# A change to a kernel

A Trainium2 kernel in raw Bass. Each change is traced through the code before it is run; then its result is given, and at the end why.

## The inputs

From the reference program:

~~~python
kernel_name = 'mk_adj_preln_d2_adj_128_7fbbe4'
~~~

The reference program's inputs, by name, type and shape:

~~~text
x: float32 [16, 1024, 128]
adj: float32 [16, 1024, 1024]
nodemask: int32 [16, 1024]
L0_gnn_W0: float32 [128, 128]
L0_gnn_b0: float32 [128]
L0_gnn_W1: float32 [128, 128]
L0_gnn_b1: float32 [128]
L0_gnn_W2: float32 [128, 128]
L0_gnn_b2: float32 [128]
L1_gnn_Wr1: float32 [128, 128]
L1_gnn_Wx1: float32 [128, 128]
L1_gnn_b1: float32 [128]
L1_gnn_g1: float32 [128]
L1_gnn_be1: float32 [128]
L1_gnn_Wr2: float32 [128, 128]
L1_gnn_Wx2: float32 [128, 128]
L1_gnn_b2: float32 [128]
L1_gnn_g2: float32 [128]
L1_gnn_be2: float32 [128]
L1_gnn_Wr3: float32 [128, 128]
L1_gnn_Wx3: float32 [128, 128]
L1_gnn_b3: float32 [128]
L1_gnn_g3: float32 [128]
L1_gnn_be3: float32 [128]
L1_gnn_Wl: float32 [384, 128]
L1_gnn_bl: float32 [128]
~~~

## The kernel

This version passes the check below. Parts that the changes do not touch are left out, as marked.

~~~python
from contextlib import ExitStack
import numpy as np
import concourse.bass as bass
from concourse import mybir
F32 = mybir.dt.float32
F32R = mybir.dt.float32r
F16 = mybir.dt.float16
BF16 = mybir.dt.bfloat16
FP8 = mybir.dt.float8e4
U8 = mybir.dt.uint8
I32 = mybir.dt.int32
ALU = mybir.AluOpType
ACT = mybir.ActivationFunctionType
AXX = mybir.AxisListType.X
G = 16
N = 1024
D = 128
NK = 8
MAGIC = 8388608.0
ONE8 = 56.0
ROUNDS = [2, 3, 4, 6, 6, 3, 3, 8]
Q = 4
ENGINES = ("pe", "act", "dve", "pool", "sp")
class Lane:
    def __init__(self, sem):
        self.sem, self.count, self.todo, self.seen = sem, 0, [], {}
class Phase:
    def __init__(self, nc, ctx, name, sems=None):
        self.nc, self.ctx, self.name = nc, ctx, name
        self.sems = {} if sems is None else sems
        self.lanes = {e: Lane(self.sem(e)) for e in ENGINES}
        self.chans = []
    def sem(self, name):
        if name not in self.sems:
            self.sems[name] = self.ctx.enter_context(self.nc.semaphore(f"{self.name}_{name}"))
        return self.sems[name]
    def sb(self, name, shape, dt=F32):
        return self.ctx.enter_context(self.nc.sbuf_tensor(f"{self.name}_{name}", shape, dt))
    def ps(self, name, shape, dt=F32):
        return self.ctx.enter_context(self.nc.psum_tensor(f"{self.name}_{name}", shape, dt))
    def chan(self, name):
        c = [self.sem(name), 0]
        self.chans.append(c)
        return c
    def _put(self, e, fn, waits, sem, by):
        lane = self.lanes[e]
        need = {}
        for s, v in flat(waits):
            if lane.seen.get(s, 0) < v:
                need[s] = max(need.get(s, 0), v)
        lane.seen.update(need)
        lane.todo.append((list(need.items()), fn, sem, by))
    def op(self, e, fn, *waits, sig=True):
        lane = self.lanes[e]
        if sig:
            lane.count += 1
        self._put(e, fn, waits, lane.sem if sig else None, 1)
        return (lane.sem, lane.count) if sig else None
    def pe(self, fn, *waits, sig=True):
        return self.op("pe", fn, *waits, sig=sig)
    def act(self, fn, *waits):
        return self.op("act", fn, *waits)
    def dve(self, fn, *waits):
        return self.op("dve", fn, *waits)
    def pool(self, fn, *waits):
        return self.op("pool", fn, *waits)
    def dma(self, e, chan, out, in_, *waits):
        chan[1] += 16
        self._put(e, lambda q: q.dma_start(out, in_), waits, chan[0], 16)
        return (chan[0], chan[1])
    def run(self):
        for c in self.chans:
            if c[1]:
                self._put("sp", None, [(c[0], c[1])], None, 0)
        def play(e, eng):
            for need, fn, sem, by in self.lanes[e].todo:
                for s, v in need:
                    eng.wait_ge(s, v)
                if fn is not None:
                    ins = fn(eng)
                    if sem is not None:
                        ins.then_inc(sem, by)
        with self.nc.Block() as block:
            block.tensor(lambda eng: play("pe", eng))
            block.scalar(lambda eng: play("act", eng))
            block.vector(lambda eng: play("dve", eng))
            block.gpsimd(lambda eng: play("pool", eng))
            block.sync(lambda eng: play("sp", eng))
def flat(ws):
    for w in ws:
        if w is None:
            continue
        if isinstance(w, tuple) and len(w) == 2 and isinstance(w[1], int):
            yield w
        else:
            yield from flat(w)
class Buf:
    def __init__(self, t):
        self.t, self.free, self.ready = t, [], None
def bc(ap, n):
    return ap.unsqueeze(2).to_broadcast([ap.shape[0], ap.shape[1], n])
def blk(k):
    return slice(k * 128, k * 128 + 128)
def build(nc, A):
    with ExitStack() as top:
        def sb(name, shape, dt=F32):
            return top.enter_context(nc.sbuf_tensor(name, shape, dt))
        C = {}
# ... lines 109 to 114 left out
        C["zero1"] = sb("zero1", [128, 2], BF16)
        C["eps"] = sb("eps", [128, 1])
        C["mf"] = sb("mf", [128, 128])
        C["mv"] = sb("mv", [128, 128])
        C["flags"] = sb("flags", [128, 128])
        C["flag"] = sb("flag", [128, 1], I32)
        S = {}
        for n in ("x1", "z1", "z2", "ag1", "ag2", "ya"):
            S[n] = nc.dram_tensor(f"scr_{n}", [G, 128, N], F32, kind="Internal").ap()
        S["keep"] = nc.dram_tensor("scr_keep", [G, NK, 128, N], U8, kind="Internal").ap()
# ... lines 125 to 130 left out
        C["W"] = sb("W", [128, 12, 128])
        C["rows"] = sb("rows", [128, 10, 128])
        C["cols"] = sb("cols", [128, 6])
        C["rdeg"] = sb("rdeg", [128, G, NK])
# ... lines 135 to 144 left out
def setup(nc, A, C):
    with ExitStack() as ctx:
        P = Phase(nc, ctx, "s")
        mi = P.sb("mi", [128, 128], I32)
        ch = P.chan("c")
        m = P.dma("sp", ch, mi[:], A["mask"])
        a = P.dve(lambda e: e.tensor_copy(C["mf"][:], mi[:]), m)
        P.dve(lambda e: e.tensor_scalar(C["mv"][:], C["mf"][:], 0.0, None, ALU.not_equal), a)
        P.dve(lambda e: e.memset(C["eps"][:], 1e-5))
        P.dve(lambda e: e.memset(C["zero1"][:], 0.0))
        P.dve(lambda e: e.memset(C["flags"][:], 0.0))
# ... lines 156 to 158 left out
        i1 = P.pool(lambda e: e.affine_select(out=C["ident"][:], in_=C["ident"][:], compare_op=ALU.not_equal,
                                              fill=1.0, base=0, pattern=[[-1, 128]], channel_multiplier=1), i0)
        P.dve(lambda e: e.tensor_copy(C["ident8"][:], C["ident"][:], saturate=False), i1)
        z0 = P.pool(lambda e: e.memset(t[:, 0, :], 0.0))
        z1 = P.pool(lambda e: e.affine_select(out=t[:, 0, :], in_=t[:, 0, :], compare_op=ALU.is_ge,
                                              fill=1.0, base=0, pattern=[[-1, 128]], channel_multiplier=1), z0)
        P.dve(lambda e: e.tensor_copy(C["tri"][:], t[:, 0, :], saturate=False), z1)
        z2 = P.pool(lambda e: e.tensor_tensor(t[:, 1, :], t[:, 0, :], C["ident"][:], ALU.add), z1)
        u = P.dve(lambda e: e.memset(C["U2"][:], 1.0))
        P.dve(lambda e: e.tensor_scalar(C["U2"][:, 0:128], t[:, 1, :], 2.0, None, ALU.mult), z2, u)
        u = P.dve(lambda e: e.memset(C["UL"][:], 2.0))
        P.dve(lambda e: e.tensor_scalar(C["UL"][:, 0:128], t[:, 1, :], 2.0, None, ALU.mult), u)
        w = P.dve(lambda e: e.memset(C["two1"][:, 1:2], 1.0))
        P.dve(lambda e: e.memset(C["zero1"][:, 1:2], 1.0), w)
        P.run()
def weights(nc, A, C):
    with ExitStack() as ctx:
        P = Phase(nc, ctx, "w")
        ch = P.chan("c")
        P.dma("sp", ch, C["W"][:], A["W"])
        P.dma("sp", ch, C["rows"][:], A["rows"].partition_broadcast(128))
        P.dma("sp", ch, C["cols"][:], A["cols"])
        P.dve(lambda e: e.memset(C["onesf"][:], 1.0))
        P.dve(lambda e: e.tensor_tensor(C["mf2"][:], C["mf"][:], C["mf"][:], ALU.mult))
        P.run()
def col8(t, g):
    return t[:, g * NK:g * NK + NK]
class LayerNorm:
    def __init__(self, P, C):
        self.P, self.C = P, C
        self.st = P.sb("lnst", [128, NK, 6])
        self.mv = P.sb("lnmv", [128, NK, 2])
        self.sd = P.sb("lnsd", [128, NK])
        self.rs = P.sb("lnrs", [128, NK])
        self.last = None
    def __call__(self, x, out, xtok, outfree):
        P = self.P
        a = [P.dve(lambda e, k=k: e.bn_stats(self.st[:, k, :], x[:, k, :]), xtok) for k in range(NK)]
        b = [P.dve(lambda e, k=k: e.bn_aggr(self.mv[:, k, :], self.st[:, k, :]), a[k], self.last) for k in range(NK)]
        s = P.act(lambda e: e.activation(self.sd[:], self.mv[:, :, 1], ACT.Sqrt, bias=self.C["eps"][:, 0:1]), b)
        r = P.dve(lambda e: e.reciprocal(self.rs[:], self.sd[:]), s)
        t = [P.dve(lambda e, k=k: e.tensor_scalar(out[:, k, :], x[:, k, :], self.mv[:, k, 0:1], self.rs[:, k:k + 1],
                                                  ALU.subtract, ALU.mult), r, outfree) for k in range(NK)]
        self.last = t[-1]
        return t[-1]
class RowNorm:
    def __init__(self, P):
        self.P = P
        self.ss = P.sb("rnss", [128, NK])
        self.s2 = P.sb("rns2", [128, NK])
        self.s3 = P.sb("rns3", [128, NK])
        self.rn = P.sb("rnrn", [128, NK])
        self.ssfree, self.last = None, None
    def __call__(self, sq, h, htok, sqfree):
        P = self.P
        a = [P.act(lambda e, k=k: e.activation(sq[:, k, :], h[:, k, :], ACT.Square, accum_out=self.ss[:, k:k + 1]),
                   htok[k], sqfree, self.ssfree) for k in range(NK)]
        c = P.dve(lambda e: e.tensor_scalar(self.s2[:], self.ss[:], 1e-24, None, ALU.max), a)
        self.ssfree = c
        d = P.act(lambda e: e.activation(self.s3[:], self.s2[:], ACT.Sqrt), c)
        return P.dve(lambda e: e.reciprocal(self.rn[:], self.s3[:]), d, self.last), a
def layer0(nc, A, C, S):
    with ExitStack() as ctx:
        P = Phase(nc, ctx, "a")
        W, rows = P.sb("W", [128, 3, 128]), P.sb("rows", [128, 3, 128])
        adj = [Buf(P.sb(f"adj{i}", [128, NK, N])) for i in range(2)]
        adjch = [P.chan(f"adj{i}") for i in range(2)]
        xt, xch, xsch = Buf(P.sb("x", [128, NK, 128])), P.chan("x"), P.chan("xs")
        xlch = P.chan("xl")
        hT = [Buf(P.sb(f"hT{i}", [128, N])) for i in range(2)]
        Hr = [Buf(P.sb(f"Hr{i}", [128, NK, 128])) for i in range(2)]
        nh = [Buf(P.sb(f"nh{i}", [128, N], F32R)) for i in range(2)]
        nl = [Buf(P.sb(f"nl{i}", [128, N], F32R)) for i in range(2)]
        tmp = Buf(P.sb("tmp", [128, NK, 128]))
        ew = [Buf(P.sb(f"ew{i}", [128, 512])) for i in range(3)]
        acc = [Buf(P.ps(f"acc{i}", [128, 512])) for i in range(2)]
        cos = [Buf(P.ps(f"cos{i}", [128, 512])) for i in range(2)]
        pp = Buf(P.ps("pp", [128, NK, 128]))
        ln = LayerNorm(P, C)
        rn = RowNorm(P)
        dil = Dilation(P, C)
        ch = P.chan("w")
        P.dma("sp", ch, W[:], A["W"][:, 0:3, :])
        wtok = P.dma("sp", ch, rows[:], A["rows"][0:3, :].partition_broadcast(128))
        units = []
        for u in range(3 * G):
            pi, r = divmod(u, 6)
            units.append((2 * pi + r % 2, r // 2))
        adjtok, later = {}, {}
        def load_adj(g):
            b = adj[g % 2]
            adjtok[g] = P.dma("sp", adjch[g % 2], b.t[:], A["adjT"][g].rearrange("(k p) n -> p k n", p=128), b.free)
        def load_x(g):
            xt.ready = P.dma("sp", xch, flat2(xt.t), A["x"][g], xt.free)
        def transposes(src, tok):
            for k in range(NK):
                t = P.pe(lambda e, k=k: e.transpose(pp.t[:, k, :], src(k), C["ident"][:]), tok, pp.free,
                         sig=(k == NK - 1))
            return t
        def load_ln(g):
            tmp.ready = P.dma("sp", xlch, flat2(tmp.t), A["x"][g], tmp.free)
            tmp.free = []
        def prep_ln(g):
            t = ln(tmp.t, tmp.t, tmp.ready, None)
            def rest():
                tt = transposes(lambda k: tmp.t[:, k, :], t)
                tmp.free = [tt]
                h = hT[g % 2]
                ev = P.act(lambda e: e.activation(h.t[:], flat2(pp.t), ACT.Relu), tt, h.free)
                pp.free = [ev]
                h.ready = ev
            return rest
        def prep_h(u):
            g, i = units[u]
            h, H, n, m = hT[g % 2], Hr[g % 2], nh[g % 2], nl[g % 2]
            for k in range(NK):
                t = P.pe(lambda e, k=k: e.matmul(pp.t[:, k, :], h.t[:, blk(k)], W[:, i, :], start=True, stop=True),
                         h.ready, pp.free, wtok, sig=(k == NK - 1))
            h.free = [t]
            H.ready = P.dve(lambda e: e.tensor_tensor(
                H.t[:], pp.t[:], rows[:, i, :].unsqueeze(1).to_broadcast([128, NK, 128]), ALU.add), t, H.free, wtok)
            pp.free = [H.ready]
            r, b = rn(tmp.t, H.t, [H.ready] * NK, tmp.free)
            v = P.dve(lambda e: e.tensor_tensor(tmp.t[:], H.t[:], bc(rn.rn[:], 128), ALU.mult), r, H.ready, b)
            rn.last = v
            def rest():
                tt = transposes(lambda k: tmp.t[:, k, :], v)
                tmp.free = [tt]
                n.ready = P.act(lambda e: e.activation(n.t[:], flat2(pp.t), ACT.Copy), tt, n.free)
                m.ready = P.dve(lambda e: e.tensor_tensor(m.t[:], flat2(pp.t), n.t[:].bitcast(F32), ALU.subtract),
                                n.ready, m.free)
                pp.free = [m.ready]
            return rest
        def evac(u, j):
            g, i = units[u]
            h = hT[g % 2]
            f = ACT.Relu if i < 2 else ACT.Copy
            t = P.act(lambda e: e.activation(h.t[:, j * 512:j * 512 + 512], acc[j].t[:], f), acc[j].ready, h.free)
            acc[j].free = [t]
            h.ready = t
        def post(u):
            g, i = units[u]
            h = hT[g % 2]
            tt = transposes(lambda k: h.t[:, blk(k)], h.ready)
            h.free = [tt]
            s = P.dve(lambda e: e.tensor_tensor(xt.t[:], pp.t[:], xt.t[:], ALU.add), tt, xt.ready)
            pp.free = [s]
            xt.free = [P.dma("sp", xsch, S["x1"][g], flat2(xt.t), s)]
        def do_cos(u, k, j):
            g, i = units[u]
            n, m, a, c = nh[g % 2], nl[g % 2], adj[g % 2], cos[j]
            parts = [(n, n), (n, m), (m, n)]
            for x, (l, r) in enumerate(parts):
                t = P.pe(lambda e, l=l, r=r, x=x: e.matmul(c.t[:], l.t[:, blk(k)], r.t[:, j * 512:j * 512 + 512],
                                                           start=(x == 0), stop=(x == 2)),
                         n.ready, m.ready, c.free, sig=(x == 2))
            w = ew[(2 * (u * NK + k) + j) % 3]
            v = P.dve(lambda e: e.tensor_tensor(w.t[:], a.t[:, k, j * 512:j * 512 + 512], c.t[:], ALU.mult),
                      t, w.free, adjtok[g])
            c.free = [v]
            w.ready = v
            if k == NK - 1 and j == 1:
                n.free = m.free = [t]
                if i == 2:
                    a.free = [v]
        def do_agg(u, k, j):
            g, i = units[u]
            H, w = Hr[g % 2], ew[(2 * (u * NK + k) + j) % 3]
            t = P.pe(lambda e: e.matmul(acc[j].t[:], H.t[:, k, :], w.t[:], start=(k == 0), stop=(k == NK - 1)),
                     w.ready, H.ready, acc[j].free if k == 0 else None)
            w.free = [t]
            acc[j].ready = t
            if k == NK - 1 and j == 1:
                H.free = [t]
        load_ln(0)
        load_adj(0)
        load_adj(1)
        prep_ln(0)()
        prep_h(0)()
        fills = [(i, k, h, A["adjT"][i]) for k in range(NK) for i in range(Q) for h in range(2)]
        for f in fills[:2 * Q]:
            dil.fill(*f)
        fills = fills[2 * Q:]
        stages = dil.stages(A, S, fills)
        lead, total, done, late = 12, 6 * G * NK, 0, []
        steps = [(u, k) for u in range(3 * G) for k in range(NK)]
        def flush():
            while late:
                late.pop(0)()
        do_cos(0, 0, 0)
        do_cos(0, 0, 1)
        for s, (u, k) in enumerate(steps):
            ends = u >= 1 and units[u - 1][1] == 2
            g2, i2 = units[u + 1] if u + 1 < 3 * G else (None, None)
            g3, i3 = units[u + 2] if u + 2 < 3 * G else (None, None)
            for j in range(2):
                half, here = 2 * s + j, 2 * k + j
                if ends and here == 0:
                    load_x(units[u - 1][0])
                    if units[u - 1][0] + 2 < G:
                        load_adj(units[u - 1][0] + 2)
                if ends and here == 4:
                    post(u - 1)
                if i2 == 0:
                    if here == (0 if u == 0 else 1):
                        if u == 0:
                            load_ln(g2)
                        later["ln"] = prep_ln(g2)
                    if here == 6:
                        later["ln"]()
                    if here == 8:
                        later["h"] = prep_h(u + 1)
                    if here == 12:
                        later["h"]()
                elif i2 is not None:
                    if here == 3:
                        later["h"] = prep_h(u + 1)
                    if here == 9:
                        later["h"]()
                if i3 == 0 and here == 14:
                    load_ln(g3)
                if s + 1 < len(steps):
                    do_cos(*steps[s + 1], j)
                do_agg(u, k, j)
                flush()
                if k == NK - 1:
                    evac(u, j)
                if half < lead and fills:
                    dil.fill(*fills.pop(0))
                while done < len(stages) and done * (total - lead) < (half + 1 - lead) * len(stages):
                    late += stages[done]() or []
                    done += 1
        flush()
        load_x(units[-1][0])
        post(3 * G - 1)
        for f in stages[done:]:
            for piece in f() or []:
                piece()
        P.run()
class Dilation:
    def __init__(self, P, C):
        self.C = C
        self.AT = [Buf(P.sb(f"AT{i}", [128, NK, N], FP8)) for i in range(Q)]
        self.R = [Buf(P.sb(f"R{i}", [128, NK, N], FP8)) for i in range(Q)]
        self.ats = [Buf(P.sb(f"ats{i}", [128, 4, 128])) for i in range(2)]
        self.af = [Buf(P.sb(f"af{i}", [128, 512])) for i in range(3)]
        self.Ab = [Buf(P.sb(f"Ab{i}", [128, N], FP8)) for i in range(2 * Q)]
        self.Au = P.sb("Au", [128, 128], FP8)
        self.X = [P.sb(f"X{i}", [128, 128], FP8) for i in range(Q)]
        self.Sd = [[P.sb(f"Sd{i}{j}", [128, 128], FP8) for j in range(2)] for i in range(Q)]
        self.v8 = P.sb("v8", [128, 128], FP8)
        self.base = P.sb("base", [128, 2, 2, 2])
        self.cnt = P.sb("cnt", [128, 2, 2])
        self.b1 = P.sb("b1", [128, Q])
        self.vr = P.sb("vr", [128, Q, 128], F16)
        self.v = [Buf(P.sb(f"v{i}", [128, 512], F16)) for i in range(3)]
        self.kp = [Buf(P.sb(f"kp{i}", [128, N], FP8)) for i in range(2)]
        self.small = {n: P.sb(f"sm_{n}", [128, Q]) for n in ("t", "sf", "sc", "va", "h", "b", "c", "b2")}
        self.D = P.ps("D", [128, 2, 512])
        self.bank = [Buf(self.D[:, b, :]) for b in range(2)]
        self.attach(P)
    def attach(self, P):
        self.P = P
        self.atsch = [P.chan(f"ats{i}") for i in range(2)]
        self.afch = [P.chan(f"af{i}") for i in range(3)]
        self.kpch = [P.chan(f"kp{i}") for i in range(2)]
        for b in (*self.AT, *self.R, *self.ats, *self.af, *self.Ab, *self.v, *self.kp, *self.bank):
            b.free, b.ready = [], None
        self.nv = self.nb = self.nk = self.nf = 0
        self.smallfree, self.vrfree = [], []
        self.b1tok, self.b1free = None, [None] * Q
        self.attok = {}
        self.atfree = {}
        self.basetok = self.autok = self.v8tok = self.ruletok = None
        self.xtok, self.xfree = [None] * Q, [None] * Q
        self.sdtok = [[None, None] for _ in range(Q)]
        self.sdfree = [[None, None] for _ in range(Q)]
        self.ranktok = [None] * Q
        self.vrtok = [None] * Q
    def fill(self, i, k, h, src):
        P, AT, a = self.P, self.AT[i], self.ats[h]
        l = P.dma("sp", self.atsch[h], a.t[:], src[h * 512:h * 512 + 512, blk(k)].rearrange("(q p) n -> p q n", p=128), a.free)
        t = P.pool(lambda e: e.tensor_scalar(AT.t[:, 4 * h:4 * h + 4, blk(k)].bitcast(U8), a.t[:], 0.0, ONE8,
                                             ALU.is_gt, ALU.mult), l, self.atfree.get((i, k)))
        a.free = [t]
        self.attok[i, k] = t
    def rowload(self, i, k, j, src):
        b, f, h = self.Ab[Q * (k % 2) + i], self.nf % 3, slice(j * 512, j * 512 + 512)
        a = self.af[f]
        self.nf += 1
        l = self.P.dma("sp", self.afch[f], a.t[:], src[:, h], a.free)
        def sign():
            b.ready = self.P.act(lambda e: e.activation(b.t[:, h], a.t[:], ACT.Sign, saturate=False), l, b.free)
            a.free = [b.ready]
        return sign
    def rank(self, i):
        return self.D[:, i // 2, (i % 2) * 144:(i % 2) * 144 + 144]
    def count(self, i, src, *waits):
        b = self.bank[i // 2]
        t = self.P.pe(lambda e: e.matmul(self.rank(i)[:, 0:129], src, self.C["U2"][:, 0:129], start=True, stop=True),
                      waits, b.free)
        self.ranktok[i] = t
        return t
    def start(self, i, k):
        P, C = self.P, self.C
# ... lines 464 to 466 left out
        if k:
            low = P.dve(lambda e: e.tensor_tensor(AT.t[:, 0:k, blk(k)], AT.t[:, 0:k, blk(k)], R.t[:, 0:k, blk(k)],
                                                  ALU.is_gt, saturate=False), at, R.ready)
        self.attok[i, k] = [at, low]
        au = P.dve(lambda e: e.scalar_tensor_tensor(self.Au[:], ab.t[:, blk(k)], 0.0, C["tri"][:], ALU.max, ALU.mult,
                                                    saturate=False), ab.ready, self.autok)
        self.xtok[i] = self.autok = P.dve(lambda e: e.scalar_tensor_tensor(
            self.X[i][:], AT.t[:, k, blk(k)], 2.0, self.Au[:], ALU.mult, ALU.subtract, saturate=False), at, au, self.xfree[i])
        others = [q for q in range(NK) if q != k]
        def counts():
            for q in others:
                P.pe(lambda e, q=q: e.matmul(self.rank(i)[:, 132:134], AT.t[:, q, blk(k)],
                                             (C["two1"] if q < k else C["zero1"])[:], start=(q == others[0]),
                                             stop=(q == others[-1])),
                     low, at, self.bank[i // 2].free, sig=False)
            self.count(i, AT.t[:, k, blk(k)], at)
        return [counts]
    def rule(self, mv, first):
        P, C, s = self.P, self.C, self.small
        num, sf, flat4 = self.cnt, s["sf"], self.cnt[:].rearrange("p b i -> p (b i)")
        D = self.D[:, :, 0:288].rearrange("p b (i c) -> p b i c", c=144)
# ... lines 488 to 490 left out
        n = P.dve(lambda e: e.tensor_tensor(num[:], D[:, :, :, 128], self.base[:, :, :, 1], ALU.add), self.ranktok,
                  self.basetok, self.smallfree)
        a = P.dve(lambda e: e.tensor_scalar(s["t"][:], flat4, 0.5, 0.5, ALU.add, ALU.mult), n)
        c = P.dve(lambda e: e.scalar_tensor_tensor(s["sc"][:], flat4, 10.5, mv, ALU.is_gt, ALU.mult), n)
        d = P.dve(lambda e: e.scalar_tensor_tensor(s["va"][:], flat4, 1.5, mv, ALU.is_gt, ALU.mult), n)
        b = P.dve(lambda e: e.tensor_scalar(sf[:], s["t"][:], MAGIC, MAGIC, ALU.add, ALU.subtract), a)
        q = P.dve(lambda e: e.tensor_tensor(s["c"][:], s["sc"][:], base(0), ALU.mult), c)
        h = P.dve(lambda e: e.scalar_tensor_tensor(s["h"][:], s["sc"][:], -4.0, s["va"][:], ALU.mult, ALU.add), c, d)
        p = P.dve(lambda e: e.tensor_tensor(s["b"][:], sf[:], s["h"][:], ALU.mult), h, b)
        b2 = P.dve(lambda e: e.tensor_tensor(s["b2"][:], s["b"][:], s["c"][:], ALU.add), p, q)
        self.ruletok = [b2, p]
        self.smallfree = []
        self.bank[0].free, self.bank[1].free = [n], [n]
        for i in range(Q):
            t = P.act(lambda e, i=i: e.activation(self.vr[:, i, :], self.rank(i)[:, 0:128], ACT.Abs,
                                                  bias=s["b2"][:, i:i + 1], scale=s["sc"][:, i:i + 1]),
                      self.ranktok, n, self.ruletok, self.vrfree)
            self.vrtok[i] = t
            self.bank[i // 2].free.append(t)
            self.smallfree.append(t)
        self.vrfree = []
    def drop(self, r, last):
        P, s = self.P, self.small
        for i in range(Q):
            new = self.Sd[i][(r + 1) % 2]
            x = P.dve(lambda e, i=i, new=new: e.scalar_tensor_tensor(
                new[:], self.vr[:, i, :], s["sf"][:, i:i + 1], self.X[i][:], ALU.is_equal, ALU.is_lt, saturate=False),
                self.vrtok[i], self.xtok[i], self.sdfree[i][(r + 1) % 2])
            self.sdtok[i][(r + 1) % 2] = x
            self.xfree[i] = x
            self.vrfree.append(x)
            self.smallfree.append(x)
        def counts():
            for i in range(Q):
                self.sdfree[i][(r + 1) % 2] = self.count(i, self.Sd[i][(r + 1) % 2][:], self.sdtok[i][(r + 1) % 2])
        return [] if last else [counts]
    def settled(self, i, r, col):
        self.v8tok = self.P.dve(lambda e: e.scalar_tensor_tensor(
            self.v8[:], self.Sd[i][0][:], 1.0, self.Sd[i][1][:], ALU.mult, ALU.not_equal, accum_out=col, saturate=False),
            self.sdtok[i], self.v8tok)
    def wide(self, i, j, r):
        P, C, s, k = self.P, self.C, self.small, self.k
# ... lines 533 to 537 left out
        qs = range(4 * j, 4 * j + 4)
        bias = self.b1[:, i:i + 1] if j else s["b"][:, i:i + 1]
        sd = self.Sd[i][(r + 1) % 2]
        for q in qs:
            lo = max(q * 128, j * 512)
            src = sd[:] if q == k else AT.t[:, q, blk(k)]
            t = P.pe(lambda e, q=q, lo=lo, src=src: e.matmul(
                w.t[:, lo - j * 512:512], src, C["UL"][:, lo - q * 128:j * 512 + 512 - q * 128],
                start=(q == qs[0]), stop=(q == qs[-1]), skip_group_check=True),
                w.free, self.sdtok[i][(r + 1) % 2], self.attok.get((i, k)), sig=(q == qs[-1]))
        a = P.act(lambda e: e.activation(v.t[:], w.t[:], ACT.Abs, bias=bias, scale=s["sc"][:, i:i + 1]),
                  t, self.ruletok, v.free, self.b1tok)
        w.free = [a]
        if j == 0:
            self.b1tok = P.act(lambda e: e.activation(self.b1[:, i:i + 1], w.t[:, 511:512], ACT.Identity,
                                                      bias=s["b"][:, i:i + 1], scale=s["sc"][:, i:i + 1]),
                               t, self.ruletok, self.b1free[i])
            w.free.append(self.b1tok)
            self.smallfree.append(self.b1tok)
        else:
            self.b1free[i] = a
        if k // 4 == j:
            self.sdfree[i][(r + 1) % 2] = t
        self.atfree[i, k] = t
        def finish():
            x = P.dve(lambda e: e.scalar_tensor_tensor(
                R.t[:, k, j * 512:j * 512 + 512], v.t[:], s["sf"][:, i:i + 1], ab.t[:, j * 512:j * 512 + 512],
                ALU.not_equal, ALU.is_lt, saturate=False), a, ab.ready, R.free)
            v.free = [x]
            ab.free = [x, self.xtok[i]]
            R.ready = x
            self.smallfree += [a, x]
        return finish
    def mask(self, i, q, dst):
        P, C, R = self.P, self.C, self.R[i]
# ... lines 573 to 575 left out
        for j in range(2):
            w = self.bank[self.nb % 2]
            self.nb += 1
            P.pe(lambda e, w=w, j=j: e.matmul(w.t[:], C["ident8"][:], R.t[:, q, j * 512:j * 512 + 512], start=True, stop=False,
                                    skip_group_check=True), R.ready, w.free, sig=False)
            for b in range(4):
                t = P.pe(lambda e, b=b, w=w, j=j: e.matmul(w.t[:, blk(b)], R.t[:, 4 * j + b, blk(q)], C["ident8"][:], start=False,
                                                 stop=(b == 3), skip_group_check=True), sig=(b == 3))
            a.append(P.act(lambda e, w=w, j=j: e.activation(kp.t[:, j * 512:j * 512 + 512], w.t[:], ACT.Relu, bias=1.0, scale=-1.0, saturate=False),
                           t, kp.free))
            w.free = [a[-1]]
        if q == NK - 1:
            R.free = [t]
        kp.free = [P.dma("sp", ch, dst, kp.t[:].bitcast(U8), a)]
    def stages(self, A, S, fills):
        C, out, pend, signs = self.C, [], [], []
        blocks = [(quad, k) for quad in range(G // Q) for k in range(NK)]
        mv = C["mv"][:].rearrange("p (g k) -> p g k", k=NK)
        todo = []
        def rowload(g0, i, k, j):
            signs.append(self.rowload(i, k, j, A["adj"][g0 + i, blk(k), :]))
        def flush():
            while pend:
                pend.pop(0)()
        def add(f):
            def piece(load=todo.pop(0) if todo else None):
                if fills:
                    self.fill(*fills.pop(0))
                if load:
                    rowload(*load)
                if signs and (len(signs) > 2 or not load):
                    signs.pop(0)()
                return f()
            out.append(piece)
        def wide(i, k, r):
            for j in range(2):
                f = self.wide(i, j, r)
                if len(pend) > 1:
                    pend.pop(0)()
                pend.append(f)
        def start(i, k):
            flush()
            return self.start(i, k)
        def check(g0, k, r):
            for i in range(Q):
                c = (g0 + i) * NK + k
                self.settled(i, r, C["flags"][:, c:c + 1])
        def refill(g0, i, k):
            if g0 + Q < G:
                fills.extend((i, k, h, A["adjT"][g0 + Q + i]) for h in range(2))
        def masks(g0, i, q):
            self.mask(i, q, S["keep"][g0 + i, q])
# ... lines 628 to 632 left out
        add(lambda: None)
        for n, (quad, k) in enumerate(blocks):
            g0, K = quad * Q, ROUNDS[k]
            if n + 1 < len(blocks):
# ... lines 637 to 651 left out
def changed(nc, C):
    with ExitStack() as ctx:
        P = Phase(nc, ctx, "n")
# ... lines 655 to 662 left out
def dilate_all(nc, A, C, S):
    with ExitStack() as ctx:
        M = Phase(nc, ctx, "g")
        mi, mf, mv = M.sb("mi", [128, Q, NK], I32), M.sb("mf", [128, Q, NK]), M.sb("mv", [128, Q, NK])
        dil = Dilation(M, C)
        M.chan("m")
        def stage(fill):
            P = Phase(nc, ctx, "g", M.sems)
            dil.attach(P)
            fill(P)
            P.run()
            for s in P.sems.values():
                nc.sync.sem_clear(s)
            nc.all_engine_barrier()
        with nc.Fori(0, G // Q) as quad:
            def graph(t, i):
                return t[bass.ds(quad * Q + i, 1)]
            def load(P):
                t = P.dma("sp", P.chan("m"), mi[:].rearrange("p i k -> p (i k)"), A["mask"][:, bass.ds(quad * Q * NK, Q * NK)])
                a = P.dve(lambda e: e.tensor_copy(mf[:], mi[:]), t)
                P.dve(lambda e: e.tensor_scalar(mv[:], mf[:], 0.0, None, ALU.not_equal), a)
                for k in range(NK):
                    for i in range(Q):
                        for h in range(2):
                            dil.fill(i, k, h, graph(A["adjT"], i).rearrange("o n m -> (o n) m"))
            def start(k):
                def fill(P):
                    for i in range(Q):
                        for j in range(2):
                            dil.rowload(i, k, j, graph(A["adj"], i).rearrange("o n m -> (o n) m")[blk(k), :])()
                    for i in range(Q):
                        dil.start(i, k)[0]()
                    dil.rule(mv[:, :, k], True)
                    dil.drop(0, False)[0]()
                return fill
            def again(k):
                def fill(P):
                    dil.rule(mv[:, :, k], False)
                    dil.drop(0, False)[0]()
                return fill
            def wide(P):
                for i in range(Q):
                    for j in range(2):
                        dil.wide(i, j, 0)()
            def masks(i, q):
                def fill(P):
                    dil.mask(i, q, graph(S["keep"], i)[:, q].rearrange("o p n -> (o p) n"))
                return fill
# ... lines 711 to 719 left out
class Sage:
    def __init__(self, P, A, C, S, adjs, kps, on_dve=NK):
        self.on_dve = on_dve
        self.P, self.A, self.C, self.S = P, A, C, S
        self.adj = [Buf(P.sb(f"adj{i}", [128, NK, N])) for i in range(adjs)]
        self.adjch = [P.chan(f"adj{i}") for i in range(adjs)]
        self.kp = [Buf(P.sb(f"kp{i}", [128, NK, N], FP8)) for i in range(kps)]
        self.kpch = [P.chan(f"kp{i}") for i in range(kps)]
        self.acc = [Buf(P.ps(f"acc{i}", [128, 512])) for i in range(2)]
        self.masked = {}
        self.ltok = {}
    def load(self, g):
        P, n = self.P, len(self.adj)
        b, c = self.adj[g % n], self.kp[g % len(self.kp)]
        a = P.dma("sp", self.adjch[g % n], b.t[:], self.A["adjT"][g].rearrange("(k p) n -> p k n", p=128), b.free)
        m = P.dma("sp", self.kpch[g % len(self.kp)], c.t[:].bitcast(U8), self.S["keep"][g].rearrange("k p n -> p k n"), c.free)
        self.ltok[g] = [a, m]
    def mask(self, g):
        P, n = self.P, len(self.adj)
        b, c = self.adj[g % n], self.kp[g % len(self.kp)]
        self.masked[g] = [(P.dve if q < self.on_dve else P.pool)(
            lambda e, q=q: e.tensor_tensor(b.t[:, q, :], b.t[:, q, :], c.t[:, q, :], ALU.mult), self.ltok[g])
            for q in range(NK)]
        c.free = self.masked[g]
    def agg(self, g, rows, tok, js=(0, 1)):
        P, b = self.P, self.adj[g % len(self.adj)]
        for j in js:
            for q in range(NK):
                t = P.pe(lambda e, q=q, j=j: e.matmul(self.acc[j].t[:], rows[:, q, :], b.t[:, q, j * 512:j * 512 + 512],
                                                      start=(q == 0), stop=(q == NK - 1)),
                         tok, self.masked[g][q], self.acc[j].free if q == 0 else None, sig=(q == NK - 1))
            self.acc[j].ready = t
        return t
    def evac(self, dst, free, js=(0, 1)):
        P = self.P
        for j in js:
            t = P.act(lambda e, j=j: e.activation(dst[:, j * 512:j * 512 + 512], self.acc[j].t[:], ACT.Copy),
                      self.acc[j].ready, free)
            self.acc[j].free = [t]
        return t
def flat2(t):
    return t[:].rearrange("p k d -> p (k d)")
class Dense:
    def __init__(self, P, C, transposed):
        self.P, self.C = P, C
        self.p1 = Buf(P.ps("p1", [128, NK, 128]))
        self.p2 = Buf(P.ps("p2", [128, NK, 128]))
        self.o = [Buf(P.sb(f"o{i}", [128, NK, 128])) for i in range(2)]
        self.z = [Buf(P.sb(f"z{i}", [128, NK, 128])) for i in range(2)]
        self.zT = transposed
        self.rn = RowNorm(P)
        self.rm = P.sb("rm", [128, NK])
        self.rmfree = None
    def mm(self, dst, lhsT, rhs, *waits):
        P = self.P
        for k in range(NK):
            t = P.pe(lambda e, k=k: e.matmul(dst.t[:, k, :], lhsT[:, blk(k)], rhs, start=True, stop=True),
                     waits, dst.free, sig=(k == NK - 1))
        return t
    def products(self, aggT, hT, Wr, Wx, waits):
        self.a = self.mm(self.p1, aggT, Wr, waits)
        self.b = self.mm(self.p2, hT, Wx, waits)
        return self.a, self.b
    def rows(self, g, bias, rank1=None, between=None):
        P, C, o, z = self.P, self.C, self.o[g % 2], self.z[g % 2]
        c = P.dve(lambda e: e.tensor_tensor(o.t[:], self.p2.t[:], bias.unsqueeze(1).to_broadcast([128, NK, 128]),
                                            ALU.add), self.b, o.free)
        self.p2.free = [c]
        f = [P.dve(lambda e, k=k: e.scalar_tensor_tensor(o.t[:, k, :], self.p1.t[:, k, :], C["rdeg"][:, g, k:k + 1],
                                                         o.t[:, k, :], ALU.mult, ALU.add), self.a, c) for k in range(NK)]
        self.p1.free = [f[-1]]
        if rank1 is not None:
            f = [P.dve(lambda e, k=k: e.scalar_tensor_tensor(o.t[:, k, :], rank1, C["rho"][:, g, k:k + 1],
                                                             o.t[:, k, :], ALU.mult, ALU.add), f[k]) for k in range(NK)]
        if between:
            between()
        r, s = self.rn(z.t, o.t, f, z.free)
        m = P.dve(lambda e: e.tensor_tensor(self.rm[:], self.rn.rn[:], col8(C["mf"], g), ALU.mult), r, self.rmfree)
        self.rn.last = m
        z.ready = [P.act(lambda e, k=k: e.activation(z.t[:, k, :], o.t[:, k, :], ACT.Relu, scale=self.rm[:, k:k + 1]),
                         m, f[k], s[k], z.free) for k in range(NK)]
        o.free = self.rmfree = [z.ready[-1]]
        z.free = []
    def turn(self, g, stats):
        P, z, zT = self.P, self.z[g % 2], self.zT(g)
        for k in range(NK):
            t = P.pe(lambda e, k=k: e.transpose(self.p2.t[:, k, :], z.t[:, k, :], self.C["ident"][:]), z.ready,
                     self.p2.free, sig=(k == NK - 1))
        z.free.append(t)
        zT.ready = P.act(lambda e: e.activation(zT.t[:], flat2(self.p2.t), ACT.Copy), t, zT.free)
        self.p2.free = [zT.ready]
        zT.free = [P.dve(lambda e, j=j: e.bn_stats(stats[:, 2 * g + j, :], zT.t[:, j * 512:j * 512 + 512]), zT.ready)
                   for j in range(2)]
def pair(bufs):
    return lambda g: bufs[g % 2]
def layer1_first(nc, A, C, S):
    with ExitStack() as ctx:
        P = Phase(nc, ctx, "b")
        sg = Sage(P, A, C, S, 3, 2)
        dn = Dense(P, C, pair([Buf(P.sb(f"zT{i}", [128, N])) for i in range(2)]))
        ln = LayerNorm(P, C)
# ... lines 821 to 824 left out
        hT, aT = Buf(P.sb("hT", [128, N])), Buf(P.sb("aT", [128, N]))
# ... lines 826 to 832 left out
        xtok, degfree = {}, []
        def load(g):
            xtok[g] = P.dma("sp", xch[g % 2], flat2(x[g % 2].t), S["x1"][g], x[g % 2].free)
            sg.load(g)
# ... lines 837 to 896 left out
def nc_stats(P, C):
    return P.sb("stats", [128, 2 * G, 6])
def st_all(P, dn):
    return [(P.lanes["dve"].sem, P.lanes["dve"].count)]
def fold(P, C, stats, l, waits):
    ag = P.sb("ag", [128, 2])
    sd = P.sb("bsd", [128, 1])
# ... lines 904 to 917 left out
        P.dve(lambda e: e.tensor_copy(C["rows"][:, 6, :], pv[:]), m)
        P.dve(lambda e: e.tensor_scalar(C["W"][:, w, :], C["W"][:, w, :], s, None, ALU.mult), m, d)
def affine(P, C, l, z, *waits, pool=False):
    if pool:
        return P.pool(lambda e: e.tensor_scalar(z, z, C["s"][:, l - 1:l], C["t"][:, l - 1:l], ALU.mult, ALU.add), *waits)
    return P.act(lambda e: e.activation(z, z, ACT.Identity, bias=C["t"][:, l - 1:l], scale=C["s"][:, l - 1:l]), *waits)
def layer1_next(nc, A, C, S, l):
    with ExitStack() as ctx:
        P = Phase(nc, ctx, f"c{l}")
        sums, nb = l == 2, 3
# ... lines 928 to 937 left out
            py = Buf(P.ps("py", [128, NK, 128]))
# ... lines 939 to 959 left out
        def norm(g):
            tok[g].append(affine(P, C, l - 1, zi[g % nb].t[:], tok[g], pool=not sums))
        def layer(g, between=None):
            i = g % nb
            a, b = dn.products(ai[i].t, zi[i].t, C["W"][:, 1 + 2 * l, :], C["W"][:, 2 + 2 * l, :], tok[g])
            ai[i].free, zi[i].free = [a], [b]
            dn.rows(g, C["rows"][:, 2 + l, :], C["rows"][:, 6, :], between)
        def out_product(g):
            i = g % nb
            m = dn.mm(py, zi[i].t, C["W"][:, 7 + l, :], tok[g])
            zi[i].free.append(m)
            return m
# ... lines 972 to 976 left out
            b = P.pool(lambda e: e.tensor_tensor(yb.t[:], C["rows"][:, 9, :].unsqueeze(1).to_broadcast([128, NK, 128]),
                                                 bc(col8(C["mf"], g), 128), ALU.mult), yb.free)
# ... lines 979 to 981 left out
        def out_part(g, m):
            Y, X = yi[g % 2], xi[g % 2]
            e = P.pool(lambda e: e.tensor_tensor(Y.t[:], Y.t[:], X.t[:], ALU.add), Y.ready, X.ready)
            a = [P.act(lambda e, k=k: e.activation(yy.t[:, k, :], py.t[:, k, :], ACT.Copy,
                                                   scale=C["mf2"][:, g * NK + k:g * NK + k + 1]), m, yy.free)
                 for k in range(NK)]
            py.free = [a[-1]]
            t = P.pool(lambda e: e.tensor_tensor(C["part"][:, g, :], flat2(Y.t), flat2(yy.t), ALU.add), e, a)
            yy.free, Y.free, X.free = [t], [t], [e]
        def turn(g):
            dn.turn(g, stats)
            if sums:
                zT = dn.zT(g)
                zT.free.append(P.dma("act", zch[g % 2], S["z2"][g], zT.t[:], zT.ready))
# ... lines 996 to 1020 left out
                    def between(g=g):
                        m.append(out_product(g))
                        if g:
                            turn(g - 1)
# ... lines 1025 to 1037 left out
def final(nc, A, C, S):
    with ExitStack() as ctx:
        P = Phase(nc, ctx, "f")
        och = P.chan("o")
        pp = [Buf(P.ps(f"p{i}", [128, NK, 128])) for i in range(4)]
# ... lines 1043 to 1055 left out
def kernel(**inputs):
    import concourse.bacc as bacc
    from concourse.bass_utils import run_bass_kernel_spmd as run
    I = {k: np.asarray(v) for k, v in inputs.items()}
    adj = np.ascontiguousarray(I["adj"])
# ... lines 1061 to 1067 left out
    W = [I["L0_gnn_W0"], I["L0_gnn_W1"], I["L0_gnn_W2"], I["L1_gnn_Wr1"], I["L1_gnn_Wx1"], I["L1_gnn_Wr2"],
# ... lines 1069 to 1078 left out
    for name, a in arrays.items():
        feed[f"in_{name}"] = a
        args[name] = nc.dram_tensor(f"in_{name}", a.shape, mybir.dt.from_np(a.dtype), kind="ExternalInput").ap()
    args["out"] = nc.dram_tensor("out_0", (G, 128, N), F32, kind="ExternalOutput").ap()
# ... lines 1083 to 1087 left out
~~~

## The check

Each version is built for the chip and then run in the instruction-level simulator with its race detector on. The run must end, and the outputs must be finite and agree with the reference within bounds. A version can fail by a data race, a semaphore race, a deadlock, NaN or inf, wrong values, a read of memory that it has not written, or a refusal by the build. The simulator fills memory that was never written with NaN and refuses most reads of bytes that still belong to an earlier tile.

## Change 1, to the kernel above

~~~diff
--- before.py
+++ after.py
@@ -192,10 +192,14 @@
         self.rs = P.sb("lnrs", [128, NK])
         self.last = None
     def __call__(self, x, out, xtok, outfree):
+        return self.rows(x, out, self.moments(x, xtok), outfree)
+    def moments(self, x, xtok):
         P = self.P
         a = [P.dve(lambda e, k=k: e.bn_stats(self.st[:, k, :], x[:, k, :]), xtok) for k in range(NK)]
         b = [P.dve(lambda e, k=k: e.bn_aggr(self.mv[:, k, :], self.st[:, k, :]), a[k], self.last) for k in range(NK)]
-        s = P.act(lambda e: e.activation(self.sd[:], self.mv[:, :, 1], ACT.Sqrt, bias=self.C["eps"][:, 0:1]), b)
+        return P.act(lambda e: e.activation(self.sd[:], self.mv[:, :, 1], ACT.Sqrt, bias=self.C["eps"][:, 0:1]), b)
+    def rows(self, x, out, s, outfree):
+        P = self.P
         r = P.dve(lambda e: e.reciprocal(self.rs[:], self.sd[:]), s)
         t = [P.dve(lambda e, k=k: e.tensor_scalar(out[:, k, :], x[:, k, :], self.mv[:, k, 0:1], self.rs[:, k:k + 1],
                                                   ALU.subtract, ALU.mult), r, outfree) for k in range(NK)]
@@ -210,19 +214,25 @@
         self.rn = P.sb("rnrn", [128, NK])
         self.ssfree, self.last = None, None
     def __call__(self, sq, h, htok, sqfree):
+        a = self.sums(sq, h, htok, sqfree)
+        return self.inverse(self.root(a)), a
+    def sums(self, sq, h, htok, sqfree):
         P = self.P
-        a = [P.act(lambda e, k=k: e.activation(sq[:, k, :], h[:, k, :], ACT.Square, accum_out=self.ss[:, k:k + 1]),
-                   htok[k], sqfree, self.ssfree) for k in range(NK)]
+        return [P.act(lambda e, k=k: e.activation(sq[:, k, :], h[:, k, :], ACT.Square, accum_out=self.ss[:, k:k + 1]),
+                      htok[k], sqfree, self.ssfree) for k in range(NK)]
+    def root(self, a):
+        P = self.P
         c = P.dve(lambda e: e.tensor_scalar(self.s2[:], self.ss[:], 1e-24, None, ALU.max), a)
         self.ssfree = c
-        d = P.act(lambda e: e.activation(self.s3[:], self.s2[:], ACT.Sqrt), c)
-        return P.dve(lambda e: e.reciprocal(self.rn[:], self.s3[:]), d, self.last), a
+        return P.act(lambda e: e.activation(self.s3[:], self.s2[:], ACT.Sqrt), c)
+    def inverse(self, d):
+        return self.P.dve(lambda e: e.reciprocal(self.rn[:], self.s3[:]), d, self.last)
 def layer0(nc, A, C, S):
     with ExitStack() as ctx:
         P = Phase(nc, ctx, "a")
         W, rows = P.sb("W", [128, 3, 128]), P.sb("rows", [128, 3, 128])
         adj = [Buf(P.sb(f"adj{i}", [128, NK, N])) for i in range(2)]
-        adjch = [P.chan(f"adj{i}") for i in range(2)]
+        adjch = [[P.chan(f"adj{i}{k}") for k in range(NK)] for i in range(2)]
         xt, xch, xsch = Buf(P.sb("x", [128, NK, 128])), P.chan("x"), P.chan("xs")
         xlch = P.chan("xl")
         hT = [Buf(P.sb(f"hT{i}", [128, N])) for i in range(2)]
@@ -245,9 +255,10 @@
             pi, r = divmod(u, 6)
             units.append((2 * pi + r % 2, r // 2))
         adjtok, later = {}, {}
-        def load_adj(g):
+        def load_adj(g, ks):
             b = adj[g % 2]
-            adjtok[g] = P.dma("sp", adjch[g % 2], b.t[:], A["adjT"][g].rearrange("(k p) n -> p k n", p=128), b.free)
+            for k in ks:
+                adjtok[g, k] = P.dma("sp", adjch[g % 2][k], b.t[:, k, :], A["adjT"][g, blk(k), :], b.free)
         def load_x(g):
             xt.ready = P.dma("sp", xch, flat2(xt.t), A["x"][g], xt.free)
         def transposes(src, tok):
@@ -259,36 +270,49 @@
             tmp.ready = P.dma("sp", xlch, flat2(tmp.t), A["x"][g], tmp.free)
             tmp.free = []
         def prep_ln(g):
-            t = ln(tmp.t, tmp.t, tmp.ready, None)
-            def rest():
-                tt = transposes(lambda k: tmp.t[:, k, :], t)
+            h, st = hT[g % 2], {}
+            def a():
+                st["s"] = ln.moments(tmp.t, tmp.ready)
+            def b():
+                st["t"] = ln.rows(tmp.t, tmp.t, st["s"], None)
+            def c():
+                tt = transposes(lambda k: tmp.t[:, k, :], st["t"])
                 tmp.free = [tt]
-                h = hT[g % 2]
-                ev = P.act(lambda e: e.activation(h.t[:], flat2(pp.t), ACT.Relu), tt, h.free)
-                pp.free = [ev]
-                h.ready = ev
-            return rest
+                h.ready = P.act(lambda e: e.activation(h.t[:], flat2(pp.t), ACT.Relu), tt, h.free)
+                pp.free = [h.ready]
+            return a, b, c
         def prep_h(u):
             g, i = units[u]
             h, H, n, m = hT[g % 2], Hr[g % 2], nh[g % 2], nl[g % 2]
-            for k in range(NK):
-                t = P.pe(lambda e, k=k: e.matmul(pp.t[:, k, :], h.t[:, blk(k)], W[:, i, :], start=True, stop=True),
-                         h.ready, pp.free, wtok, sig=(k == NK - 1))
-            h.free = [t]
-            H.ready = P.dve(lambda e: e.tensor_tensor(
-                H.t[:], pp.t[:], rows[:, i, :].unsqueeze(1).to_broadcast([128, NK, 128]), ALU.add), t, H.free, wtok)
-            pp.free = [H.ready]
-            r, b = rn(tmp.t, H.t, [H.ready] * NK, tmp.free)
-            v = P.dve(lambda e: e.tensor_tensor(tmp.t[:], H.t[:], bc(rn.rn[:], 128), ALU.mult), r, H.ready, b)
-            rn.last = v
-            def rest():
-                tt = transposes(lambda k: tmp.t[:, k, :], v)
+            st = {}
+            def a():
+                for k in range(NK):
+                    t = P.pe(lambda e, k=k: e.matmul(pp.t[:, k, :], h.t[:, blk(k)], W[:, i, :], start=True, stop=True),
+                             h.ready, pp.free, wtok, sig=(k == NK - 1))
+                h.free = [t]
+                st["t"] = t
+            def b():
+                H.ready = P.dve(lambda e: e.tensor_tensor(
+                    H.t[:], pp.t[:], rows[:, i, :].unsqueeze(1).to_broadcast([128, NK, 128]), ALU.add),
+                    st["t"], H.free, wtok)
+                pp.free = [H.ready]
+                st["sq"] = rn.sums(tmp.t, H.t, [H.ready] * NK, tmp.free)
+            def c():
+                st["d"] = rn.root(st["sq"])
+            def d():
+                r = rn.inverse(st["d"])
+                st["v"] = rn.last = P.dve(lambda e: e.tensor_tensor(tmp.t[:], H.t[:], bc(rn.rn[:], 128), ALU.mult),
+                                          r, H.ready, st["sq"])
+            def f():
+                tt = transposes(lambda k: tmp.t[:, k, :], st["v"])
                 tmp.free = [tt]
+                st["tt"] = tt
                 n.ready = P.act(lambda e: e.activation(n.t[:], flat2(pp.t), ACT.Copy), tt, n.free)
+            def o():
                 m.ready = P.dve(lambda e: e.tensor_tensor(m.t[:], flat2(pp.t), n.t[:].bitcast(F32), ALU.subtract),
                                 n.ready, m.free)
                 pp.free = [m.ready]
-            return rest
+            return a, b, c, d, f, o
         def evac(u, j):
             g, i = units[u]
             h = hT[g % 2]
@@ -298,12 +322,15 @@
             h.ready = t
         def post(u):
             g, i = units[u]
-            h = hT[g % 2]
-            tt = transposes(lambda k: h.t[:, blk(k)], h.ready)
-            h.free = [tt]
-            s = P.dve(lambda e: e.tensor_tensor(xt.t[:], pp.t[:], xt.t[:], ALU.add), tt, xt.ready)
-            pp.free = [s]
-            xt.free = [P.dma("sp", xsch, S["x1"][g], flat2(xt.t), s)]
+            h, st = hT[g % 2], {}
+            def a():
+                st["t"] = transposes(lambda k: h.t[:, blk(k)], h.ready)
+                h.free = [st["t"]]
+            def b():
+                s = P.dve(lambda e: e.tensor_tensor(xt.t[:], pp.t[:], xt.t[:], ALU.add), st["t"], xt.ready)
+                pp.free = [s]
+                xt.free = [P.dma("sp", xsch, S["x1"][g], flat2(xt.t), s)]
+            return a, b
         def do_cos(u, k, j):
             g, i = units[u]
             n, m, a, c = nh[g % 2], nl[g % 2], adj[g % 2], cos[j]
@@ -314,7 +341,7 @@
                          n.ready, m.ready, c.free, sig=(x == 2))
             w = ew[(2 * (u * NK + k) + j) % 3]
             v = P.dve(lambda e: e.tensor_tensor(w.t[:], a.t[:, k, j * 512:j * 512 + 512], c.t[:], ALU.mult),
-                      t, w.free, adjtok[g])
+                      t, w.free, adjtok[g, k])
             c.free = [v]
             w.ready = v
             if k == NK - 1 and j == 1:
@@ -331,10 +358,10 @@
             if k == NK - 1 and j == 1:
                 H.free = [t]
         load_ln(0)
-        load_adj(0)
-        load_adj(1)
-        prep_ln(0)()
-        prep_h(0)()
+        load_adj(0, range(NK))
+        for f in (*prep_ln(0), *prep_h(0)):
+            f()
+        load_adj(1, range(NK))
         fills = [(i, k, h, A["adjT"][i]) for k in range(NK) for i in range(Q) for h in range(2)]
         for f in fills[:2 * Q]:
             dil.fill(*f)
@@ -342,6 +369,10 @@
         stages = dil.stages(A, S, fills)
         lead, total, done, late = 12, 6 * G * NK, 0, []
         steps = [(u, k) for u in range(3 * G) for k in range(NK)]
+        agenda = {}
+        def plan(here, pieces, gap):
+            for n, f in enumerate(pieces):
+                agenda.setdefault(here + n * gap, []).append(f)
         def flush():
             while late:
                 late.pop(0)()
@@ -355,28 +386,20 @@
                 half, here = 2 * s + j, 2 * k + j
                 if ends and here == 0:
                     load_x(units[u - 1][0])
-                    if units[u - 1][0] + 2 < G:
-                        load_adj(units[u - 1][0] + 2)
-                if ends and here == 4:
-                    post(u - 1)
-                if i2 == 0:
-                    if here == (0 if u == 0 else 1):
-                        if u == 0:
-                            load_ln(g2)
-                        later["ln"] = prep_ln(g2)
-                    if here == 6:
-                        later["ln"]()
-                    if here == 8:
-                        later["h"] = prep_h(u + 1)
-                    if here == 12:
-                        later["h"]()
-                elif i2 is not None:
-                    if here == 3:
-                        later["h"] = prep_h(u + 1)
-                    if here == 9:
-                        later["h"]()
+                    plan(here + 3, post(u - 1), 1)
+                if ends and units[u - 1][0] + 2 < G and here < NK:
+                    load_adj(units[u - 1][0] + 2, [here])
+                if i2 == 0 and here == 0:
+                    if u == 0:
+                        load_ln(g2)
+                    plan(1, prep_ln(g2), 2)
+                    plan(6, prep_h(u + 1), 1)
+                elif i2 is not None and here == 0:
+                    plan(3 if not ends else 5, prep_h(u + 1), 1)
                 if i3 == 0 and here == 14:
                     load_ln(g3)
+                for f in agenda.pop(here, []):
+                    f()
                 if s + 1 < len(steps):
                     do_cos(*steps[s + 1], j)
                 do_agg(u, k, j)
@@ -390,7 +413,8 @@
                     done += 1
         flush()
         load_x(units[-1][0])
-        post(3 * G - 1)
+        for f in post(3 * G - 1):
+            f()
         for f in stages[done:]:
             for piece in f() or []:
                 piece()
~~~

### Trace

1. Hunks in order.
- LayerNorm: `__call__` becomes `moments` (`st`, `mv`, `sd`) plus `rows` (`rs`, `out`).
- RowNorm: `sums` (`ss`), `root` (`s2`, `s3`), `inverse` (`rn`).
- `adjch`: 2 channels become 2 x 8, one per slot and k.
- `load_adj(g, ks)`: one DMA per k, [128, 1024] f32; token key `(g, k)`.
- `prep_ln`: three pieces; `prep_h`: six; `post`: two. They touch `tmp`, `pp` (4 KiB, two PSUM banks), `hT`, `Hr`, `nh`, `nl`, `xt`.
- `do_cos` waits `adjtok[g, k]`.
- Prologue: `load_adj(1, ...)` follows the first prep.
- `agenda`/`plan` replace the `here` tests; the tail calls both post pieces.

2. LayerNorm. Do the split parts keep their waits? `moments` waits `xtok`, each aggregate waits `a[k]` and `self.last`, and the Sqrt waits `b`. `rows` begins with the reciprocal waiting `s`, and each output op waits `r`. The in-place write of `tmp` therefore follows bn_stats through a, b, s and r. Rewriting `rs` follows the previous readers through `self.last`, b and s. `self.last = t[-1]` and the return stay in `rows` as unchanged lines. Method names `moments` and `rows` do not collide with the attributes st, mv, sd, rs, last.

3. RowNorm. `sums` waits `htok[k]`, `sqfree`, `ssfree`; `root` waits all of a and sets `ssfree`; `inverse` waits `d` and `self.last`. Can `s2` be rewritten while an earlier Sqrt reads it? The new max waits ACT counts later than that Sqrt, so no. `s3` is rewritten only after a DVE count later than the old reciprocal. In `return self.inverse(self.root(a)), a` Dense still gets the same pair. Attribute `rn` and the new methods have different names.

4. Channels. Phase "a" has 5 lanes, 16 adj, x, xs, xl, w, and 7 for Dilation (2 + 3 + 2): 32 semaphores, against the 256 on the core, of which some are reserved. Names run `adj00` to `adj17`, all distinct. Can two increments of one channel serve one wait? Channel (0, k) goes to 16 for graph 0 and to 32 for graph 2. The second DMA waits `b.free`, which is `[v]`, the last DVE multiply on that slot. The DVE waited for 16 on all eight channels before that v, in queue order, so every earlier wait has been passed. `run` waits for the final count of each channel on SP.

5. Are adjacency tiles loaded before use and not overwritten early? Units run (0,0),(1,0),(0,1),(1,1),(0,2),(1,2),(2,0),(3,0). At u=5, `ends` holds because unit 4 has i=2, and `here` 0 to 7 loads graph 2, k=0..7. `a.free = [v]` for graph 0 was set by do_cos(4,7,1), called in step (4,6), so it exists. Unit 6's first do_cos is called in step (5,7), here 14, after all eight tokens exist. At u=6, graph 3 goes to slot 1, whose free token came from do_cos(5,7,1) in step (5,6). At u=47 the graph would be 16, and `+ 2 < G` stops it. The shapes match: `b.t[:, k, :]` and `A["adjT"][g, blk(k), :]` are both 128 x 1024.

6. Prologue: `load_adj(0, range(NK))`, then all nine pieces, then graph 1. The do_cos calls after that find n.ready, m.ready and `adjtok[0, 0]`. Graph 1 is first wanted at step (0,7).

7. Agenda, ordinary trip u=1: `units[2]` is (0,1), so i2=1 and `ends` is false. Pieces a,b,c,d,f,o fall on here 3 to 8. Piece a reads `hT[0]`, whose `h.ready` came from evac(0,·) at here 14 and 15 of u=0. `H.free` was set by do_agg(0,7,1), and `n.free` by do_cos(0,7,1). o is called at 8 and do_cos(2,0) at 14, so `m.ready` is current. At u=0 load_ln(1) precedes the plan; ln falls on 1,3,5 and h on 6..11. Nothing reaches past 15, and pieces are planned before `agenda.pop(here, [])`, so none is left for a later unit.

8. Does the crowded trip, u=5, mix up `pp` or `hT[0]`? It plans post(4) at 3,4, ln(2) at 1,3,5 and h(6) at 6..11. List 3 is post's a, then ln's b. Post's a transposes `hT[0]` into `pp` after `pp.free`, and sets `h.free`. Post's b at 4 adds and sets `pp.free = [s]`. Ln's c at 5 reads these current lists: its transposes wait s, and its Relu into `hT[0]` waits the post transposes through `h.free`. h(6).a at 6 then waits that Relu. One user follows another throughout.

9. Between prep_h's pieces `pp.free` is momentarily old: after a, until b sets H.ready; after f, until o sets m.ready. Does any other `pp` user fall in these gaps? The six pieces occupy adjacent slots, and post and ln lie before slot 6. At u=47 only post(46) is planned, at 3 and 4. So no. The ACT read in f and the DVE read in o share banks, but o waits `n.ready`.

10. `tmp`: load_ln for the next graph comes at here 14, after f (7 or 10) set `tmp.free = [tt]`. tt waited v, v waited `st["sq"]`, so all older accesses are covered. load_ln clears the list; ln's c refills it before `sums` waits it at here 7. At u=5 ln's a at 1 uses `tmp.ready` from here 14 of u=4.

11. `xt`: load_x at here 0 waits the older store; post's b at 4 waits `xt.ready`. Tail: load_x, then both pieces of post(47), with `pp.free` from post(46).b. The x1 writes stay one per graph.

12. Late binding: the queue lambdas run in `run`. Do any catch rebound names? Inside the pieces, h, H, n, m and i belong to one call of prep_h or post; loop indices are bound by `k=k`; `transposes` has its own `src`. The main loop's f, u, k belong to layer0 and are shadowed in each helper.

13. Deadlock: each wait takes a token already created by an earlier call, so the call order is a valid serial order for all queues, SP included. A skipped wait in `seen` is one that lane has already made at an equal or higher count.

14. The bodies of `stages`, `start` and `rule` are partly left out. Their printed calls and the `fills` order do not change here, and their buffers and banks are separate from those moved.

15. Weighing: no fault was found. The riskiest new access is ln's Relu into `hT` and its transposes into `pp` right after the split post; `h.free = [st["t"]]` and `pp.free = [s]`, both set before slot 5, close it. The forecast is a pass, with a small doubt for the unseen lines.

Verdict before the run: it passes the check (chance of passing: 93 in 100).

### Result

The version passed the check.

## Why change 1 passed

A near version failed with a semaphore race:

~~~text
SemaphoreRace: DVE (I-13940) waits for semaphore $111 a_adj0 >= 16, which can be met by SP (I-22225) (incremented it to 16) and also by SP (I-22232) (incremented it to 128): on hardware the wait may pass after either.
~~~

From that version to this one:

~~~diff
--- before.py
+++ after.py
@@ -233,5 +233,5 @@
         W, rows = P.sb("W", [128, 3, 128]), P.sb("rows", [128, 3, 128])
         adj = [Buf(P.sb(f"adj{i}", [128, NK, N])) for i in range(2)]
-        adjch = [P.chan(f"adj{i}") for i in range(2)]
+        adjch = [[P.chan(f"adj{i}{k}") for k in range(NK)] for i in range(2)]
         xt, xch, xsch = Buf(P.sb("x", [128, NK, 128])), P.chan("x"), P.chan("xs")
         xlch = P.chan("xl")
@@ -259,5 +259,5 @@
             b = adj[g % 2]
             for k in ks:
-                adjtok[g, k] = P.dma("sp", adjch[g % 2], b.t[:, k, :], A["adjT"][g, blk(k), :], b.free)
+                adjtok[g, k] = P.dma("sp", adjch[g % 2][k], b.t[:, k, :], A["adjT"][g, blk(k), :], b.free)
         def load_x(g):
             xt.ready = P.dma("sp", xch, flat2(xt.t), A["x"][g], xt.free)
~~~

The easiest place to break this change was the split of one adjacency load into eight DMAs per graph, each with its own token. The line that keeps it right is `adjch = [[P.chan(f"adj{i}{k}") for k in range(NK)] for i in range(2)]`, with `adjch[g % 2][k]` in `load_adj`.

The near version sent all eight DMAs of a slot through `adjch[g % 2]`. Their tokens ran 16, 32, up to 128 on `a_adj0`, and nothing ordered them among themselves, since none waited for another. The message shows the DVE wait for 16, reachable by SP's increment to 16 and also by its increment to 128. The likely pair is the k=0 and k=7 tiles of graph 0.

The rule comes from the Trainium skill's DMA page: up to 16 engines each post +1 as they finish, completion is not FIFO, so early increments of one DMA can fill another's count. It asks for one semaphore per in-flight buffer.

With its own channel per k, the wait for 16 has one source. The second load, which raises the channel to 32, waits `b.free`, set to a DVE multiply queued after all eight waits. The earlier kernel was protected by loading the whole slot with a single DMA. On a chip the near version is not run.

The trace in hindsight. The forecast was right. Step 4 decided it: it asked "Can two increments of one channel serve one wait?" and answered with 16 per channel for graph 0, 32 for graph 2, and the DVE order through `b.free`. The near run failed on exactly that question. The counts hold: 5 + 16 + 4 + 7 = 32 semaphores, nine prologue pieces, agenda slots 3 to 8 and 6 to 11. Step 14 sets aside left-out lines, and the pass settles that doubt for the simulator's check only.

To carry over. When one DMA is split into several that may be in flight together, check that each token waited on separately has its own semaphore, and that a reuse of that semaphore is ordered after the earlier wait or after the increments that wait counted.
